# A change to a kernel

A Trainium2 kernel in raw Bass. Each change is traced through the code before it is run; then its result is given, and at the end why.

## The inputs

From the reference program:

~~~python
kernel_name = 'mk_conv_preact_d4_conv_nchw128_r2_f963cf'
~~~

The reference program's inputs, by name, type and shape:

~~~text
x: float32 [16, 64, 64, 64]
L0_conv_experts: float32 [4, 64, 64, 3, 3]
L0_conv_bias: float32 [4, 64]
L0_conv_w1: float32 [32, 64]
L0_conv_b1: float32 [32]
L0_conv_w2: float32 [4, 32]
L0_conv_b2: float32 [4]
L1_conv_w_d: float32 [64, 64, 9]
L1_conv_b_d: float32 [64]
L1_conv_w_u: float32 [64, 64, 9]
L1_conv_b_u: float32 [64]
L1_conv_w_r: float32 [64, 64, 9]
L1_conv_b_r: float32 [64]
L1_conv_w_l: float32 [64, 64, 9]
L1_conv_b_l: float32 [64]
L2_conv_qk_w: float32 [128, 64]
L2_conv_qk_b: float32 [128]
L2_conv_lepe_w: float32 [64, 1, 3, 3]
L2_conv_lepe_b: float32 [64]
L3_conv_w_d: float32 [64, 64, 9]
L3_conv_b_d: float32 [64]
L3_conv_w_u: float32 [64, 64, 9]
L3_conv_b_u: float32 [64]
L3_conv_w_r: float32 [64, 64, 9]
L3_conv_b_r: float32 [64]
L3_conv_w_l: float32 [64, 64, 9]
L3_conv_b_l: float32 [64]
~~~

## The kernel

This version passes the check below. Parts that the changes do not touch are left out, as marked.

~~~python
from contextlib import ExitStack
import concourse.bass as bass
from concourse import mybir
P = 128
B, C, H, W = 16, 64, 64, 64
HALF = 64
J = 32
GROUPS = 32
KTAPS = 9
NBLK = 5
NB = B // 2
PADJ = 2
STEPS = 63
F32 = mybir.dt.float32
F32R = mybir.dt.float32r
I32 = mybir.dt.int32
ALU = mybir.AluOpType
ACT = mybir.ActivationFunctionType
AX_X = mybir.AxisListType.X
def semaphores(nc, ctx, tag):
    taken = []
    def sem(name):
        taken.append(nc.alloc_semaphore(name=f"{tag}_{name}"))
        return taken[-1]
    def clear():
        nc.clear_and_free_semaphores(taken)
        nc.all_engine_barrier()
    ctx.callback(clear)
    return sem
def sweep_pair(nc, ctx, S, base, w_taps, biases, tag):
    def sb(name, shape, dt=F32):
        return ctx.enter_context(nc.sbuf_tensor(f"{tag}_{name}", shape, dt))
    sem = semaphores(nc, ctx, tag)
    w_raw = sb("w_raw", [P, 2, NBLK * P])
    w_hi = sb("w_hi", [P, 2, NBLK * P], F32R)
    w_lo = sb("w_lo", [P, 2, NBLK * P], F32R)
    bias = sb("bias", [P, 2])
    neg_bias = sb("neg_bias", [P, 2])
    row_b = [sb(f"row_b{p}", [P, J, NB]) for p in range(2)]
    x_hi = [sb(f"x_hi{p}", [P, J + 2 * PADJ, NB], F32R) for p in range(2)]
    x_lo = [sb(f"x_lo{p}", [P, J + 2 * PADJ, NB], F32R) for p in range(2)]
    conv = [ctx.enter_context(nc.psum_tensor(f"{tag}_conv{p}", [P, 512], F32)) for p in range(2)]
    w_zeroed = sem("w_zeroed")
    w_loaded = sem("w_loaded")
    b_loaded = sem("b_loaded")
    b_ready = sem("b_ready")
    w_hi_ready = sem("w_hi_ready")
    w_ready = sem("w_ready")
    pads_ready = sem("pads_ready")
    row_b_ready = [sem(f"row_b_ready{p}") for p in range(2)]
    conv_done = [sem(f"conv_done{p}") for p in range(2)]
    new_ready = [sem(f"new_ready{p}") for p in range(2)]
    hi_ready = [sem(f"hi_ready{p}") for p in range(2)]
    lo_ready = [sem(f"lo_ready{p}") for p in range(2)]
    def slots(p):
        return slice(base + p * NB, base + (p + 1) * NB)
    def turned(ap):
        return ap.rearrange("p j b -> p b j")
    def inner(tile):
        return turned(tile[:, PADJ:PADJ + J, :])
    def row_of(p, row):
        return S[:, slots(p), row, :]
    def sums(p):
        return turned(conv[p][:, 0:NB * J].rearrange("p (j b) -> p j b", b=NB))
    def biased(p):
        return turned(row_b[p][:, :, :])
    with nc.Block() as block:
        @block.sync
        def _(sp):
            sp.wait_ge(w_zeroed, 1)
            for k in range(2):
                blocks = w_raw[:, k, :].rearrange("p (s o c) -> p s o c", s=NBLK, o=2)
                for pi in range(2):
                    for po in range(2):
                        s0 = 1 if pi < po else 0
                        s1 = NBLK - 1 if pi > po else NBLK
                        t0 = 2 * s0 + pi - po
                        sp.dma_start(blocks[pi * HALF:(pi + 1) * HALF, s0:s1, po, :],
                                     w_taps[k][:, t0:t0 + 2 * (s1 - s0) - 1:2, :]).then_inc(w_loaded, 16)
        @block.gpsimd
        def _(pool):
            for k in range(2):
                for half in range(2):
                    pool.dma_start(bias[half * HALF:(half + 1) * HALF, k:k + 1],
                                   biases[k].rearrange("(c a) -> c a", a=1)).then_inc(b_loaded, 16)
        @block.scalar
        def _(act):
            act.wait_ge(b_loaded, 64)
            for k in range(2):
                with act.Fori(0, STEPS) as i:
                    row = act.snap(i + 1 if k == 0 else i * -1 + (STEPS - 1))
                    step = act.snap(i + (k * STEPS + 1))
                    for p in range(2):
                        act.wait_ge(hi_ready[p], step)
                        nc.scalar.activation(biased(p), row_of(p, bass.ds(row, 1)),
                                             ACT.Identity, bias=bias[:, k:k + 1]).then_inc(row_b_ready[p], 1)
        @block.vector
        def _(dve):
            nc.vector.memset(w_raw[:, :, :], 0.0).then_inc(w_zeroed, 1)
            for p in range(2):
                nc.vector.memset(x_hi[p][:, :, :].bitcast(F32), 0.0).then_inc(pads_ready, 1)
                nc.vector.memset(x_lo[p][:, :, :].bitcast(F32), 0.0).then_inc(pads_ready, 1)
            dve.wait_ge(b_loaded, 64)
            nc.vector.tensor_scalar_mul(neg_bias[:, :], bias[:, :], -1.0).then_inc(b_ready, 1)
            dve.wait_ge(pads_ready, 4)
            for p in range(2):
                nc.vector.tensor_copy(inner(x_hi[p]), row_of(p, 0)).then_inc(hi_ready[p], 1)
                dve.wait_ge(hi_ready[p], 1)
                nc.vector.tensor_tensor(inner(x_lo[p]), row_of(p, 0), inner(x_hi[p]).bitcast(F32), ALU.subtract).then_inc(lo_ready[p], 1)
            dve.wait_ge(w_loaded, 8 * 16)
            nc.vector.tensor_copy(w_hi[:, :, :], w_raw[:, :, :]).then_inc(w_hi_ready, 1)
            dve.wait_ge(w_hi_ready, 1)
            nc.vector.tensor_tensor(w_lo[:, :, :], w_raw[:, :, :], w_hi[:, :, :].bitcast(F32),
                                    ALU.subtract).then_inc(w_ready, 1)
            dve.wait_ge(b_ready, 1)
            for k in range(2):
                with dve.Fori(0, STEPS) as i:
                    row = dve.snap(i + 1 if k == 0 else i * -1 + (STEPS - 1))
                    step = dve.snap(i + (k * STEPS + 1))
                    for p in range(2):
                        new = row_of(p, bass.ds(row, 1))
                        dve.wait_ge(row_b_ready[p], step)
                        dve.wait_ge(conv_done[p], step)
                        nc.vector.scalar_tensor_tensor(
                            out=new, in0=sums(p), scalar=neg_bias[:, k:k + 1], in1=biased(p),
                            op0=ALU.max, op1=ALU.add).then_inc(new_ready[p], 1)
                        dve.wait_ge(new_ready[p], step)
                        nc.vector.tensor_scalar(inner(x_hi[p]), new, 1.0, None, ALU.mult).then_inc(hi_ready[p], 1)
                        dve.wait_ge(hi_ready[p], step + 1)
                        nc.vector.tensor_tensor(inner(x_lo[p]), new, inner(x_hi[p]).bitcast(F32), ALU.subtract).then_inc(lo_ready[p], 1)
        @block.tensor
        def _(pe):
            pe.wait_ge(w_ready, 1)
            for k in range(2):
                with pe.Fori(0, STEPS) as i:
                    step = pe.snap(i + (k * STEPS + 1))
                    for p in range(2):
                        out = conv[p][:, 0:NB * J]
                        pe.wait_ge(hi_ready[p], step)
                        for s in range(NBLK):
                            for n, w in enumerate((w_hi, w_lo)):
                                nc.tensor.matmul(out, w[:, k, s * P:(s + 1) * P], x_hi[p][:, s:s + J, :],
                                                 start=(s == 0 and n == 0), stop=False)
                        pe.wait_ge(lo_ready[p], step)
                        for s in range(NBLK):
                            mm = nc.tensor.matmul(out, w_hi[:, k, s * P:(s + 1) * P], x_lo[p][:, s:s + J, :],
                                                  start=False, stop=(s == NBLK - 1))
                        mm.then_inc(conv_done[p], 1)
def relayout(nc, ctx, S, tag):
    MOVES = [[(0, 0, 0, J), (1, 0, 0, J), (0, 1, 0, J // 2)], [(0, 1, J // 2, J), (1, 1, 0, J)]]
    sem = semaphores(nc, ctx, tag)
    moved = [sem(f"moved_{e}") for e in ("dve", "act")]
    def quarter(b, pw, ph, h0, h1):
        src = S[pw * HALF:(pw + 1) * HALF, bass.ds(b + 1, 1), :, :].rearrange("p a (h q) w -> p (a q) h w", q=2)[:, ph, h0:h1]
        dst = S[ph * HALF:(ph + 1) * HALF, bass.ds(b, 1), :, :].rearrange("p a (w q) h -> p (a q) h w", q=2)[:, pw, h0:h1]
        return dst, src
    with nc.Block() as block:
        @block.vector
        def _(dve):
            with dve.Fori(0, B) as b:
                for move in MOVES[0]:
                    nc.vector.tensor_copy(*quarter(b, *move)).then_inc(moved[0], 1)
                for m, moves in zip(moved, MOVES):
                    dve.wait_ge(m, b * len(moves) + len(moves))
        @block.scalar
        def _(act):
            with act.Fori(0, B) as b:
                for move in MOVES[1]:
                    nc.scalar.copy(*quarter(b, *move)).then_inc(moved[1], 1)
                for m, moves in zip(moved, MOVES):
                    act.wait_ge(m, b * len(moves) + len(moves))
def wait_from(eng, sem, value):
    if not isinstance(value, int) or value > 0:
        eng.wait_ge(sem, value)
CH = 4
CB = J // CH
WP = W + 2
KE = 4
HID = 32
PER_LOOP = 29
NORM_OPS = [4, 7, 10, 14]
PER = 4
TURNS = 3
GN_EPS = 1e-5
class Chain:
    def __init__(self, eng, sem):
        self.eng, self.sem, self.count, self.offset = eng, sem, 0, 0
    def step(self, instruction):
        instruction.then_inc(self.sem, 1)
        self.count += 1
        self.eng.wait_ge(self.sem, self.offset + self.count)
    def carry(self, pause):
        self.eng.tensor_tensor(pause, pause, pause, ALU.mult).then_inc(self.sem, 1)
        self.count += 1
    def mark(self, instruction):
        instruction.then_inc(self.sem, 1)
        self.count += 1
        return self.count
    def wait_for(self, mark):
        self.eng.wait_ge(self.sem, self.offset + mark)
    def turn(self, t, per_turn):
        self.offset, self.per_turn, self.start = t * per_turn, per_turn, self.count
    def leave(self, turns):
        assert self.count - self.start == self.per_turn, self.count - self.start
        self.count += (turns - 1) * self.per_turn
        self.offset = 0
NEWTON_STEPS = 11
def newton_rsqrt(eng, chain, out, guess, half_var, one_half, tmp, ready):
    for i in range(3):
        chain.step(eng.tensor_tensor(tmp, guess, guess, ALU.mult))
        chain.step(eng.tensor_tensor(tmp, tmp, half_var, ALU.mult))
        chain.step(eng.tensor_tensor(tmp, one_half, tmp, ALU.subtract))
        if i < 2:
            chain.step(eng.tensor_tensor(guess, guess, tmp, ALU.mult))
    eng.tensor_tensor(out, guess, tmp, ALU.mult).then_inc(ready, 1)
def rsqrt_guess(nc, chain, guess, half, var):
    chain.step(nc.vector.tensor_scalar(half.bitcast(I32), var.bitcast(I32), 1, None, ALU.logical_shift_right))
    chain.step(nc.vector.tensor_scalar(var, var, 0.5, None, ALU.mult))
    return nc.vector.tensor_scalar(guess.bitcast(I32), half.bitcast(I32), -1.0, float(0x5f3759df), ALU.mult, ALU.add)
def dyn_conv(nc, ctx, S, x_in, x1_out, experts, bias_k, w1, b1, w2, b2, group_avg):
    def sb(name, shape, dt=F32):
        return ctx.enter_context(nc.sbuf_tensor(f"dc_{name}", shape, dt))
    sem = semaphores(nc, ctx, "dc")
    raw = [sb(f"raw{u}", [P, J, W]) for u in range(PER)]
    xn = S[:, 0, :, :].rearrange("p a b -> p (a b)").rearrange("p (u m i w) -> p u m i w", u=2, m=2, i=CB)
    xz_hi = [sb(f"xz_hi{u}", [P, 2, CB, WP], F32R) for u in range(2)]
    xz_lo = [sb(f"xz_lo{u}", [P, 2, CB, WP], F32R) for u in range(2)]
    ex = sb("ex", [P, KE, 2 * 3, P])
    w_mix = sb("w_mix", [P, 2 * 3, P])
    w_hi = sb("w_hi", [P, 2 * 3, P], F32R)
    w_lo = sb("w_lo", [P, 2 * 3, P], F32R)
    avg = sb("avg", [P, P])
    ones = sb("ones", [HID, P])
    w1s = sb("w1s", [P, HID])
    zeros = sb("zeros", [P, W])
    bn = sb("bn", [P, 2, CH, 6])
    small = sb("small", [P, 72])
    pause = small[:, 70:71]
    b1s, h, w2s, w2h = small[0:HID, 0:1], small[0:HID, 1:2], small[0:HID, 4:8], small[0:HID, 8:12]
    b2s, bks = small[:, 12:16], small[:, 16:20]
    logit, prob, alpha, bprod = small[:, 20:24], small[:, 24:28], small[:, 28:32], small[:, 32:36]
    top, total, beff, gmean = small[:, 36:37], small[:, 37:38], small[:, 38:39], small[:, 39:40]
    stat = [small[:, 40 + 4 * i:44 + 4 * i].rearrange("p (a b) -> p a b", a=2) for i in range(3)]
    mv, me, gs = stat
    sq = small[:, 52:54]
    var = small[:, 54:56]
    guess, sq_pool, three_halves = small[:, 64:66], small[:, 66:68], small[:, 68:70]
    affine = [small[:, 56 + 4 * u:60 + 4 * u].rearrange("p (b a) -> p b a", b=2) for u in range(2)]
    conv = [ctx.enter_context(nc.psum_tensor(f"dc_conv{u}", [P, 512], F32)) for u in range(2)]
    tiny = ctx.enter_context(nc.psum_tensor("dc_tiny", [P, 512], F32))
    hid_ps, logit_ps = tiny[0:HID, 8:9], tiny[:, 16:16 + KE]
    group_ps = tiny[:, 0:4].rearrange("p (a b) -> p a b", a=2)
    consts_in, ex_zeroed, ex_in, set_up = sem("consts_in"), sem("ex_zeroed"), sem("ex_in"), sem("set_up")
    raw_in = [sem(f"raw_in{u}") for u in range(PER)]
    x1_stored, s_done = sem("x1_stored"), sem("s_done")
    xn_ready, hi_ready, lo_ready = sem("xn_ready"), sem("hi_ready"), sem("lo_ready")
    conv_done, evac_done, w_ready = sem("conv_done"), sem("evac_done"), sem("w_ready")
    me_ready, group_done, var_ready = sem("me_ready"), sem("group_done"), sem("var_ready")
    rstd_ready, affine_ready, gmean_ready = sem("rstd_ready"), sem("affine_ready"), sem("gmean_ready")
    hid_done, h_ready, w2h_ready = sem("hid_done"), sem("h_ready"), sem("w2h_ready")
    logit_done, logit_ready, prob_ready = sem("logit_done"), sem("logit_ready"), sem("prob_ready")
    dve_step, pool_step = sem("dve_step"), sem("pool_step")
    RES, INP, BOTH = slice(0, 1), slice(1, 2), slice(0, 2)
    def chunk(t, q):
        return t[:, q * CB:(q + 1) * CB, :].rearrange("p i w -> p (i w)")
    def slot_move(n, u, parity, ph, pw):
        part = slice(ph * HALF, (ph + 1) * HALF)
        dst = S[pw * HALF:(pw + 1) * HALF, bass.ds(n + 1, 1), :, :].rearrange("p a (h q) w -> p (a q) h w", q=2)[:, ph]
        src = raw[u][part, :, :].rearrange("p i (w q) -> p q i w", q=2)[:, pw]
        return dst, src, affine[parity][part, 0, RES], affine[parity][part, 1, RES]
    def cols(n):
        return INP if isinstance(n, int) and n == 0 else RES if isinstance(n, int) and n == B - 1 else BOTH
    def walk(eng, sample, chain=None, per_turn=0):
        sample(0, 0)
        sample(0, 1)
        with eng.Fori(0, TURNS) as t:
            if chain:
                chain.turn(t, per_turn)
            for k in range(2, 2 + PER):
                sample(t, k)
        if chain:
            chain.leave(TURNS)
        sample(TURNS, 2)
        sample(TURNS, 3)
    with nc.Block() as block:
        @block.sync
        def _(sp):
            def load(n, u):
                for half in range(2):
                    sp.dma_start(raw[u][half * HALF:(half + 1) * HALF, :, :],
                                 x_in[bass.ds(n, 1), :, :, half, :].rearrange("a c i w -> (a c) i w")
                                 ).then_inc(raw_in[u], 16)
            def store(n, u):
                sp.wait_ge(evac_done, n * CH + CH)
                sp.dma_start(x1_out[bass.ds(n, 1), :, :].rearrange("a p f -> (a p) f"),
                             raw[u][:, :, :].rearrange("p i w -> p (i w)")).then_inc(x1_stored, 16)
            for n in range(PER):
                load(n, n)
            with sp.Fori(0, B // PER - 1) as t:
                for u in range(PER):
                    n = t * PER + u
                    store(n, u)
                    sp.wait_ge(x1_stored, n * 16 + 16)
                    sp.wait_ge(s_done, n * 4 + 4)
                    load(n + PER, u)
            for n in range(B - PER, B):
                store(n, n % PER)
            sp.wait_ge(x1_stored, 16 * B)
        @block.gpsimd
        def _(pool):
            pool.dma_start(avg[:, :], group_avg).then_inc(consts_in, 16)
            for half in range(2):
                pool.dma_start(w1s[half * HALF:(half + 1) * HALF, :], w1).then_inc(consts_in, 16)
                pool.dma_start(bks[half * HALF:(half + 1) * HALF, :], bias_k).then_inc(consts_in, 16)
            pool.dma_start(b1s, b1.rearrange("(c a) -> c a", a=1)).then_inc(consts_in, 16)
            pool.dma_start(w2s, w2).then_inc(consts_in, 16)
            pool.dma_start(b2s, b2.rearrange("(a k) -> a k", a=1).to_broadcast([P, KE])).then_inc(consts_in, 16)
            chain = Chain(pool, pool_step)
            def rstd(r, parity, c):
                pool.wait_ge(var_ready, r + 1)
                newton_rsqrt(nc.gpsimd, chain, affine[parity][:, 0, c], guess[:, c], var[:, c], three_halves[:, c], sq_pool[:, c], rstd_ready)
            def low(n, q):
                u = q % 2
                pool.wait_ge(hi_ready, n * CH + (q + 1))
                nc.gpsimd.tensor_tensor(xz_lo[u][:, :, :, 1:W + 1], xn[:, u, :, :, :],
                                        xz_hi[u][:, :, :, 1:W + 1].bitcast(F32), ALU.subtract).then_inc(lo_ready, 1)
            def sample(t, k):
                n = t * PER + k
                low(n, 0)
                low(n, 1)
                rstd(n + 1, k % 2, cols(n))
                low(n, 2)
                low(n, 3)
            pool.wait_ge(set_up, 7)
            rstd(0, 1, INP)
            walk(pool, sample, chain, PER * NEWTON_STEPS)
            rstd(B + 1, 0, RES)
        @block.scalar
        def _(act):
            act.wait_ge(ex_zeroed, 1)
            for m, pi, po, kh in ((0, 0, 0, 1), (0, 0, 1, 0), (0, 1, 0, 2), (0, 1, 1, 1), (1, 0, 1, 2), (1, 1, 0, 0)):
                for k in range(KE):
                    act.dma_start(ex[pi * HALF:(pi + 1) * HALF, k, 3 * m:3 * m + 3, po * C:(po + 1) * C],
                                   experts[:, k, kh, :, :]).then_inc(ex_in, 16)
            def normalise(t, k, q):
                n, u, x = t * PER + k, q % 2, raw[k % PER]
                scale, shift = affine[(k + 1) % 2][:, 0, INP], affine[(k + 1) % 2][:, 1, INP]
                ev, od = slice(0, HALF), slice(HALF, P)
                act.wait_ge(affine_ready, n + 1)
                wait_from(act, lo_ready, n * CH + (q - 1))
                parts = [(slice(0, P), 0, 0, q * CB, CB), (ev, 1, 0, q * CB + 1, CB), (od, 1, 0, q * CB - 1, CB)]
                if q == 0:
                    parts[2] = (od, 1, 1, 0, CB - 1)
                    nc.scalar.activation(xn[od, u, 1, 0, :], zeros[od, :], ACT.Identity).then_inc(xn_ready, 1)
                if q == CH - 1:
                    parts[1] = (ev, 1, 0, q * CB + 1, CB - 1)
                    nc.scalar.activation(xn[ev, u, 1, CB - 1, :], zeros[ev, :], ACT.Identity).then_inc(xn_ready, 1)
                for part, m, to, at, rows in parts:
                    nc.scalar.activation(xn[part, u, m, to:to + rows, :], x[part, at:at + rows, :], ACT.Identity,
                                         bias=shift[part, :], scale=scale[part, :]).then_inc(xn_ready, 1)
            def hidden(m):
                act.wait_ge(hid_done, m + 1)
                nc.scalar.activation(h, hid_ps, ACT.Relu, bias=b1s, scale=0.5).then_inc(h_ready, 1)
            def exps(m):
                act.wait_ge(logit_ready, m + 1)
                nc.scalar.activation(prob, logit, ACT.Exp, accum_out=total).then_inc(prob_ready, 1)
            def to_slot(n, u, parity, round_):
                act.wait_ge(affine_ready, round_ + 1)
                for pw in range(2):
                    dst, src, scale, shift = slot_move(n, u, parity, 1, pw)
                    nc.scalar.activation(dst, src, ACT.Identity, bias=shift, scale=scale).then_inc(s_done, 1)
            def sample(t, k):
                n = t * PER + k
                first, last = isinstance(n, int) and n == 0, isinstance(n, int) and n == B - 1
                normalise(t, k, 1)
                normalise(t, k, 2)
                normalise(t, k, 3)
                if not last:
                    hidden(n + 1)
                if not first:
                    to_slot(n - 1, (k - 1) % PER, k % 2, n + 1)
                if not last:
                    normalise(t, k + 1, 0)
                    exps(n + 1)
            act.wait_ge(set_up, 7)
            act.wait_ge(consts_in, 8 * 16)
            hidden(0)
            normalise(0, 0, 0)
            exps(0)
            walk(act, sample)
            to_slot(B - 1, (B - 1) % PER, 0, B + 1)
        @block.tensor
        def _(pe):
            def group(r, c):
                pe.wait_ge(me_ready, r + 1)
                nc.tensor.matmul(group_ps[:, c, :], avg[:, :], me[:, c, :], start=True, stop=True).then_inc(group_done, 1)
            def hid(m):
                pe.wait_ge(gmean_ready, m + 1)
                nc.tensor.matmul(hid_ps, w1s[:, :], gmean, start=True, stop=True).then_inc(hid_done, 1)
            def logits(m):
                pe.wait_ge(w2h_ready, m + 1)
                nc.tensor.matmul(logit_ps, ones[:, :], w2h, start=True, stop=True).then_inc(logit_done, 1)
            def products_high(n, q, m):
                g, u = n * CH + q, q % 2
                if m == 0:
                    pe.wait_ge(hi_ready, g + 1)
                    wait_from(pe, evac_done, g - 1)
                    if q == 0:
                        pe.wait_ge(w_ready, n + 1)
                for dw in range(3):
                    for j, w in enumerate((w_hi, w_lo)):
                        nc.tensor.matmul(conv[u][:, :], w[:, 3 * m + dw, :], xz_hi[u][:, m, :, dw:dw + W],
                                         start=(m == dw == j == 0), stop=False)
            def products_low(n, q):
                g, u = n * CH + q, q % 2
                pe.wait_ge(lo_ready, g + 1)
                for m in range(2):
                    for dw in range(3):
                        mm = nc.tensor.matmul(conv[u][:, :], w_hi[:, 3 * m + dw, :], xz_lo[u][:, m, :, dw:dw + W],
                                              start=False, stop=(m == 1 and dw == 2))
                mm.then_inc(conv_done, 1)
            def sample(t, k):
                n = t * PER + k
                last = isinstance(n, int) and n == B - 1
                products_high(n, 0, 0)
                products_high(n, 0, 1)
                products_low(n, 0)
                group(n + 1, cols(n))
                products_high(n, 1, 0)
                products_high(n, 1, 1)
                products_low(n, 1)
                products_high(n, 2, 0)
                if not last:
                    hid(n + 1)
                products_high(n, 2, 1)
                products_low(n, 2)
                if not last:
                    logits(n + 1)
                products_high(n, 3, 0)
                products_high(n, 3, 1)
                products_low(n, 3)
            pe.wait_ge(consts_in, 8 * 16)
            pe.wait_ge(set_up, 7)
            group(0, INP)
            hid(0)
            logits(0)
            walk(pe, sample)
            group(B + 1, RES)
        @block.vector
        def _(dve):
            chain = Chain(dve, dve_step)
            marks = {}
            def input_stats(t, k, q):
                if q == 0:
                    dve.wait_ge(raw_in[k % PER], t * 32 + 32 * (k // PER + 1))
                marks["input"] = chain.mark(nc.vector.bn_stats(bn[:, 1, q, :], chunk(raw[k % PER], q)))
            def aggregate(kind, which):
                chain.wait_for(marks[kind])
                chain.carry(pause)
                chain.step(nc.vector.bn_aggr(mv[:, which, :], bn[:, which, :, :]))
            def squares(c):
                chain.step(nc.vector.tensor_tensor(sq[:, c], mv[:, c, 0], mv[:, c, 0], ALU.mult))
                nc.vector.tensor_copy(me[:, c, 0], mv[:, c, 0])
                nc.vector.tensor_tensor(me[:, c, 1], sq[:, c], mv[:, c, 1], ALU.add).then_inc(me_ready, 1)
            def group_var(r, c):
                dve.wait_ge(group_done, r + 1)
                chain.step(nc.vector.tensor_copy(gs[:, c, :], group_ps[:, c, :]))
                chain.step(nc.vector.tensor_tensor(sq[:, c], gs[:, c, 0], gs[:, c, 0], ALU.mult))
                chain.step(nc.vector.scalar_tensor_tensor(out=var[:, c], in0=gs[:, c, 1], scalar=GN_EPS, in1=sq[:, c],
                                                          op0=ALU.add, op1=ALU.subtract))
                rsqrt_guess(nc, chain, guess[:, c], sq[:, c], var[:, c]).then_inc(var_ready, 1)
            def group_affine(r, parity, c):
                dve.wait_ge(rstd_ready, r + 1)
                nc.vector.scalar_tensor_tensor(out=affine[parity][:, 1, c], in0=gs[:, c, 0], scalar=-1.0,
                                               in1=affine[parity][:, 0, c], op0=ALU.mult,
                                               op1=ALU.mult).then_inc(affine_ready, 1)
                dve.wait_ge(affine_ready, r + 1)
            def gate_mean(parity):
                nc.vector.tensor_scalar(gmean, mv[:, INP, 0], affine[parity][:, 0, INP], affine[parity][:, 1, INP],
                                        ALU.mult, ALU.add).then_inc(gmean_ready, 1)
            def to_slot(n, u, parity):
                for pw in range(2):
                    dst, src, scale, shift = slot_move(n, u, parity, 0, pw)
                    nc.vector.tensor_scalar(dst, src, scale, shift, ALU.mult, ALU.add).then_inc(s_done, 1)
            def gate_hidden(m):
                dve.wait_ge(h_ready, m + 1)
                nc.vector.tensor_scalar(w2h, w2s, h, None, ALU.mult).then_inc(w2h_ready, 1)
            def softmax_in(m):
                dve.wait_ge(logit_done, m + 1)
                chain.step(nc.vector.tensor_tensor(logit, logit_ps, b2s, ALU.add))
                chain.step(nc.vector.reduce_max(top, logit, AX_X))
                nc.vector.tensor_scalar(logit, logit, top, None, ALU.subtract).then_inc(logit_ready, 1)
            def mixing_weights(m):
                dve.wait_ge(prob_ready, m + 1)
                chain.step(nc.vector.reciprocal(total, total))
                chain.step(nc.vector.tensor_scalar(alpha, prob, total, None, ALU.mult))
            def mix(m, k):
                if k == 0:
                    added = nc.vector.tensor_scalar(w_mix[:, :, :], ex[:, 0, :, :], alpha[:, 0:1], None, ALU.mult)
                else:
                    chain.wait_for(marks["mix"])
                    added = nc.vector.scalar_tensor_tensor(out=w_mix[:, :, :], in0=ex[:, k, :, :], scalar=alpha[:, k:k + 1],
                                                           in1=w_mix[:, :, :], op0=ALU.mult, op1=ALU.add)
                marks["mix"] = chain.mark(added)
            def split_weights(m):
                wait_from(dve, conv_done, m * CH)
                chain.wait_for(marks["mix"])
                chain.step(nc.vector.tensor_copy(w_hi[:, :, :], w_mix[:, :, :]))
                nc.vector.tensor_tensor(w_lo[:, :, :], w_mix[:, :, :], w_hi[:, :, :].bitcast(F32),
                                        ALU.subtract).then_inc(w_ready, 1)
            def split_chunk(n, q):
                g, u = n * CH + q, q % 2
                dve.wait_ge(xn_ready, n * NORM_OPS[-1] + NORM_OPS[q])
                wait_from(dve, conv_done, g - 1)
                nc.vector.tensor_copy(xz_hi[u][:, :, :, 1:W + 1], xn[:, u, :, :, :]).then_inc(hi_ready, 1)
            def residual(g, u_raw, q):
                dve.wait_ge(conv_done, g + 1)
                x = chunk(raw[u_raw], q)
                nc.vector.scalar_tensor_tensor(out=x, in0=conv[q % 2][:, :], scalar=beff, in1=x,
                                               op0=ALU.add, op1=ALU.add).then_inc(evac_done, 1)
                dve.wait_ge(evac_done, g + 1)
                marks["result"] = chain.mark(nc.vector.bn_stats(bn[:, 0, q, :], x))
            def effective_bias():
                chain.step(nc.vector.tensor_tensor(bprod, bks, alpha, ALU.mult))
                chain.step(nc.vector.reduce_sum(beff, bprod, AX_X))
# ... lines 526 to 596 left out
HEADS, HD = 8, 8
QR = 8
AT_LOOP = 42
PE_TAPS = [(1, 1), (0, 1), (2, 1), (0, 0)]
DVE_TAPS = [(1, 0), (1, 2), (0, 2), (2, 0), (2, 2)]
def attention(nc, ctx, S, x1, x2, x3, consts, cos_k, sin_k, cos_q, sin_q, wqk, bqk, lepe_w, lepe_b):
    def sb(name, shape, dt=F32):
        return ctx.enter_context(nc.sbuf_tensor(f"at_{name}", shape, dt))
    sem = semaphores(nc, ctx, "at")
    xr = sb("xr", [P, J, W])
    G = sb("G", [P, J, W])
    T = sb("T", [P, J + 2, C])
# ... lines 609 to 639 left out
    bank = lambda name: ctx.enter_context(nc.psum_tensor(f"at_ps_{name}", [P, 512], F32))
# ... lines 641 to 658 left out
    RES, INP = 0, 1
    lo, hi = slice(0, HALF), slice(HALF, P)
    def walk(eng, sample, chain=None, per_turn=0):
        sample(0)
        with eng.Fori(0, B - 2) as t:
# ... lines 664 to 669 left out
    def pairs(ap):
        return ap.rearrange("p i (k e) -> p i k e", e=2)
    def table(which, b):
        return tab_k[:, which, b * 8:(b + 1) * 8, :].unsqueeze(3).to_broadcast([P, 8, J, 2])
    def angle(which, c):
        return tab_q[:, which, c * QR:(c + 1) * QR].unsqueeze(2).to_broadcast([P, QR, C])
    def bank_rows(ps):
        return ps[:, :].rearrange("p (h c) -> p h c", h=QR)
    def res_rows(c):
        return res[:, :, c * QR:(c + 1) * QR].rearrange("p c h -> p h c")
    def tap_views(t, c, out):
        kh, kw = t
        c0, c1 = (1 if kh == 0 else 0), (C - 1 if kh == 2 else C)
        return out[:, :, c0:c1], T[:, kw + c * QR:kw + (c + 1) * QR, c0 + kh - 1:c1 + kh - 1]
    def slot_move(m, g, pw):
        part = slice(g * HALF, (g + 1) * HALF)
        dst = S[pw * HALF:(pw + 1) * HALF, bass.ds(m * -1 + B, 1), :, g * 16:(g + 1) * 16].rearrange("p a h w -> p (a h) w")
        src = res[part, :, :].rearrange("p c (w q) -> p q c w", q=2)[:, pw]
        return dst, src, affine[part, 0, RES:RES + 1], affine[part, 1, RES:RES + 1]
    first = lambda m: isinstance(m, int) and m == 0
    last = lambda m: isinstance(m, int) and m == B - 1
    with nc.Block() as block:
        @block.sync
        def _(sp):
            def load_x1(m):
                sp.dma_start(xr[:, :, :].rearrange("p i w -> p (i w)"),
                             x1[bass.ds(m * -1 + (B - 1), 1), :, :].rearrange("a p f -> (a p) f")).then_inc(x1_in, 16)
            def halves(ap, m):
                return [ap[bass.ds(m * -1 + (B - 1), 1)].rearrange("a c h w -> (a c) h w")[:, :, g * J:(g + 1) * J] for g in range(2)]
            def store_x2(m):
                sp.wait_ge(x2_ready, m + 1)
                for half in range(2):
                    sp.dma_start(x2[bass.ds(m * -1 + (B - 1), 1)].rearrange("a c (i q) w -> (a c) q i w", q=2)[:, half],
                                 xr[half * HALF:(half + 1) * HALF, :, :]).then_inc(x2_stored, 16)
            load_x1(0)
            store_x2(0)
            def sample(m):
                before, after = m * 32, m + 1
                if not isinstance(m, int):
                    m = sp.snap(m)
                    before, after = sp.snap(m * 32), sp.snap(m + 1)
                if not last(m):
                    sp.wait_ge(g_ready, after)
                sp.wait_ge(x2_stored, before + 32)
                if not last(m):
                    load_x1(m + 1)
                if not first(m):
                    for q in range(2):
                        sp.wait_ge(x3_stored[q], before)
                    sp.wait_ge(s_done, before)
                for g, src in enumerate(halves(x2, m)):
                    sp.dma_start(res[g * HALF:(g + 1) * HALF, :, :], src).then_inc(res_in, 16)
                if not last(m):
                    store_x2(m + 1)
                sp.wait_ge(out_added, m * 4 + 4)
                for g in range(2):
                    for q in range(2):
                        dst = x3[bass.ds(m * -1 + (B - 1), 1), q * HALF:(q + 1) * HALF, :].rearrange(
                            "a p (i w) -> (a p) i w", i=J)[:, :, g * J:(g + 1) * J]
                        src = res[g * HALF:(g + 1) * HALF, :, :].rearrange("p (i q) w -> p q i w", q=2)[:, q]
                        sp.dma_start(dst, src).then_inc(x3_stored[q], 16)
            walk(sp, sample)
            for q in range(2):
                sp.wait_ge(x3_stored[q], 32 * B)
        @block.gpsimd
        def _(pool):
# ... lines 736 to 750 left out
            def rstd(kind, r):
                pool.wait_ge(var_ready[kind], r + 1)
                c = slice(kind, kind + 1)
                newton_rsqrt(nc.gpsimd, chain, affine[:, 0, c], guess[:, c], var[:, c], three_halves[:, c], sq_pool[:, c], rstd_ready[kind])
            def to_result(m, c):
                if c == 0:
                    pool.wait_ge(res_in, m * 32 + 32)
                pool.wait_ge(lepe_ready, m * 4 + (c + 1))
                nc.gpsimd.tensor_tensor(res_rows(c), res_rows(c), lepe[c % 2], ALU.add).then_inc(out_added, 1)
            pool.wait_ge(consts_in, 16 * 16)
            pool.wait_ge(set_up, 6)
# ... lines 762 to 771 left out
            def q_sin(m, c):
                g = m * 4 + c
                pool.wait_ge(qz_ready, g + 1)
                wait_from(pool, out_done, g)
                nc.gpsimd.tensor_tensor(qs[:, :, :], qe[c % 2][:, :, :], angle(1, c), ALU.mult).then_inc(qs_ready, 1)
# ... lines 777 to 797 left out
            def normalise(m):
                act.wait_ge(affine_ready[INP], m + 1)
                wait_from(act, kv_done, m * 4)
                nc.scalar.activation(G[:, :, :].rearrange("p (i g) w -> p g i w", g=2),
                                     xr[:, :, :].rearrange("p (g i) w -> p g i w", g=2), ACT.Identity, bias=affine[:, 1, INP:INP + 1],
                                     scale=affine[:, 0, INP:INP + 1]).then_inc(g_ready, 1)
# ... lines 804 to 814 left out
            def expand(m, c):
                g = m * 4 + c
                act.wait_ge(rz_ready, g + 1)
                wait_from(act, out_done, g)
                nc.scalar.activation(rzx[:, :, :].rearrange("p (t h) (k e) -> p t h k e", h=2, e=HD),
                                     rz[:, :, :].rearrange("p t (h k) -> p t h k", h=2).unsqueeze(4).to_broadcast([P, 4, 2, HEADS, HD]),
                                     ACT.Identity).then_inc(rzx_ready, 1)
            def first_tap(m, c):
                if c == 0:
                    act.wait_ge(kv_done, m * 4 + 4)
                wait_from(act, out_added, m * 4 + (c - 1))
                t = DVE_TAPS[0]
                out, x = tap_views(t, c, lepe[c % 2])
                w = lw[:, 3 * t[0] + t[1]:3 * t[0] + t[1] + 1]
                nc.scalar.activation(out, x, ACT.Identity, bias=lb, scale=w).then_inc(lepe_begun, 1)
            def copy_turned(m, b):
                if b == 0:
                    wait_from(act, q_done, m * 4)
                    wait_from(act, lepe_done, m * 4)
                    wait_from(act, taps_done, m * 4)
                act.wait_ge(tr_done, m * 4 + (b + 1))
                nc.scalar.copy(T[:, 1 + 8 * b:9 + 8 * b, :], bank_rows(tk_ps[b % 2])).then_inc(t_ready, 1)
            def edges(m):
                act.wait_ge(t_ready, m * 6 + 4)
                nc.scalar.copy(T[hi, 0, :], T[lo, J, :]).then_inc(t_ready, 1)
                nc.scalar.copy(T[lo, J + 1, :], T[hi, 1, :]).then_inc(t_ready, 1)
            def k_exp(m, b):
                g = m * 4 + b
                act.wait_ge(kt_ready, g + 1)
                wait_from(act, kk_ready, g - 1)
                nc.scalar.activation(ke[b % 2][:, :, :], kt[b % 2][:, :, :], ACT.Exp).then_inc(ke_ready, 1)
                act.wait_ge(ke_ready, g + 1)
                nc.scalar.activation(kt[b % 2][:, :, :], kt[b % 2][:, :, :], ACT.Relu).then_inc(kr_ready, 1)
            def to_slot(m):
                act.wait_ge(affine_ready[RES], m + 1)
                for pw in range(2):
                    dst, src, scale, shift = slot_move(m, 1, pw)
                    nc.scalar.activation(dst, src, ACT.Identity, bias=shift, scale=scale).then_inc(s_done, 8)
# ... lines 853 to 885 left out
            def group(kind, r):
                pe.wait_ge(me_ready[kind], r + 1)
                nc.tensor.matmul(group_ps[:, kind, :], avg, me[:, kind, :], start=True, stop=True).then_inc(group_done[kind], 1)
# ... lines 889 to 899 left out
            def q_chunk(m, c):
                g = m * 4 + c
                if c == 0:
                    pe.wait_ge(t_ready, m * 6 + 6)
                wait_from(pe, qr_ready, g)
                nc.tensor.matmul(q_ps[:, :], wq[:, :], T[:, 1 + c * QR:1 + (c + 1) * QR, :],
                                 start=True, stop=True).then_inc(q_done, 1)
            def tap(m, c, i):
                if i == 0:
                    wait_from(pe, lepe_ready, m * 4 + (c - 1))
                out, x = tap_views(PE_TAPS[i], c, bank_rows(out_ps[c % 2]))
                mm = nc.tensor.matmul(out, diag[:, i, :], x, start=(i == 0), stop=False)
                if i == len(PE_TAPS) - 1:
                    mm.then_inc(lepe_done, 1)
# ... lines 914 to 923 left out
            def z_spread(m, c):
                g = m * 4 + c
                pe.wait_ge(rzx_ready, g + 1)
                wait_from(pe, qz_ready, g)
                for i in range(4):
                    mm = nc.tensor.transpose(zb_ps[:, i * P:(i + 1) * P], rzx[:, i * 2:i * 2 + 2, :], ident)
                mm.then_inc(zb_done, 1)
# ... lines 931 to 956 left out
            def rotate(m):
                pe.wait_ge(ab_ready, m + 1)
                nc.tensor.matmul(rot_ps[0], rot1, ab[:, :], start=True, stop=True)
                nc.tensor.matmul(rot_ps[1], rot2, ab[:, :], start=True, stop=True)
                nc.tensor.matmul(ks_ps, same_j, ks, start=True, stop=True).then_inc(rot_done, 1)
# ... lines 962 to 1020 left out
        def _(dve):
            chain = Chain(dve, dve_step)
            marks = {}
            def part_stats(kind, x, q):
                nc.vector.bn_stats(bn[:, kind, q, :], x).then_inc(dve_step, 1)
                chain.count += 1
            def stats(kind):
# ... lines 1028 to 1032 left out
                nc.vector.tensor_copy(me[:, c, 0], mv[:, c, 0])
                nc.vector.tensor_tensor(me[:, c, 1], sq[:, c], mv[:, c, 1], ALU.add).then_inc(me_ready[kind], 1)
            def group_var(kind, r):
                c = slice(kind, kind + 1)
# ... lines 1037 to 1039 left out
                chain.step(nc.vector.scalar_tensor_tensor(out=var[:, c], in0=gs[:, c, 1], scalar=GN_EPS, in1=sq[:, c],
                                                          op0=ALU.add, op1=ALU.subtract))
                rsqrt_guess(nc, chain, guess[:, c], sq[:, c], var[:, c]).then_inc(var_ready[kind], 1)
            def group_affine(kind, r):
                c = slice(kind, kind + 1)
                dve.wait_ge(rstd_ready[kind], r + 1)
                nc.vector.scalar_tensor_tensor(out=affine[:, 1, c], in0=gs[:, c, 0], scalar=-1.0,
                                               in1=affine[:, 0, c], op0=ALU.mult, op1=ALU.mult).then_inc(affine_ready[kind], 1)
            def add_x1(m):
                dve.wait_ge(x1_in, m * 16 + 16)
                nc.vector.tensor_tensor(xr[:, :, :], xr[:, :, :],
                                        S[:, bass.ds(m * -1 + (B - 1), 1), :, :].rearrange("p a w i -> p i (a w)"),
                                        ALU.add).then_inc(x2_ready, 1)
            def input_stats(m, q):
                if q == 0:
                    dve.wait_ge(x2_ready, m + 1)
                part_stats(INP, xr[:, q * 8:(q + 1) * 8, :].rearrange("p i w -> p (i w)"), q)
            def result_stats(m, q):
                if q == 0:
                    dve.wait_ge(out_added, m * 4 + 4)
                part_stats(RES, res[:, q * 16:(q + 1) * 16, :].rearrange("p i w -> p (i w)"), q)
            def to_slot(m):
                group_affine(RES, m)
                dve.wait_ge(affine_ready[RES], m + 1)
                for pw in range(2):
                    dst, src, scale, shift = slot_move(m, 0, pw)
                    nc.vector.tensor_scalar(dst, src, scale, shift, ALU.mult, ALU.add).then_inc(s_done, 8)
            def k_bias(m, b):
                g = m * 4 + b
                dve.wait_ge(k_done, g + 1)
                wait_from(dve, kv_done, g - 1)
                nc.vector.tensor_tensor(kt[b % 2][:, :, :], tk_ps[b % 2][:, :].rearrange("p (i j) -> p i j", i=8),
                                        bk[:, :].unsqueeze(1).to_broadcast([P, 8, W]), ALU.add).then_inc(kt_ready, 1)
            def k_elu(m, b):
                g = m * 4 + b
                k = kt[b % 2]
                dve.wait_ge(kr_ready, g + 1)
                nc.vector.scalar_tensor_tensor(out=k[:, :, :], in0=ke[b % 2][:, :, :], scalar=1.0, in1=k[:, :, :],
                                               op0=ALU.min, op1=ALU.add).then_inc(kk_ready, 1)
            def k_cos(m, b):
                g = m * 4 + b
# ... lines 1081 to 1088 left out
            def q_elu(m, c):
                g = m * 4 + c
                q = qe[c % 2]
                dve.wait_ge(qr_ready, g + 1)
                nc.vector.scalar_tensor_tensor(out=q[:, :, :], in0=q[:, :, :], scalar=1.0, in1=qr[c % 2][:, :, :],
                                               op0=ALU.min, op1=ALU.add).then_inc(qq_ready, 1)
            def z_eps(m, c):
                dve.wait_ge(z_done, m * 4 + (c + 1))
                marks["z"] = chain.mark(nc.vector.tensor_scalar(rz[:, :, :], zt_ps, 1e-6, None, ALU.add))
            def z_inverse(m, c):
                chain.wait_for(marks["z"])
                nc.vector.reciprocal(rz[:, :, :], rz[:, :, :]).then_inc(rz_ready, 1)
            def q_scale(m, c):
                g = m * 4 + c
                q = qe[c % 2]
                dve.wait_ge(zb_done, g + 1)
                nc.vector.tensor_tensor(q[:, :, :], q[:, :, :], bank_rows(zb_ps), ALU.mult).then_inc(qz_ready, 1)
            def q_cos(m, c):
                g = m * 4 + c
                dve.wait_ge(qz_ready, g + 1)
                nc.vector.tensor_tensor(qr[c % 2][:, :, :], qe[c % 2][:, :, :], angle(0, c), ALU.mult).then_inc(qc_ready, 1)
            def tap(m, c, i):
# ... lines 1111 to 1115 left out
                else:
                    chain.wait_for(marks["tap"])
                done = nc.vector.scalar_tensor_tensor(out=out, in0=x, scalar=w, in1=out, op0=ALU.mult, op1=ALU.add)
                if i < len(DVE_TAPS) - 1:
                    marks["tap"] = chain.mark(done)
                else:
                    done.then_inc(taps_done, 1)
            def lepe_sum(m, c):
                g = m * 4 + c
                dve.wait_ge(taps_done, g + 1)
                dve.wait_ge(out_done, g + 1)
                nc.vector.tensor_tensor(lepe[c % 2], lepe[c % 2], bank_rows(out_ps[c % 2]), ALU.add).then_inc(lepe_ready, 1)
            def weights(m):
                dve.wait_ge(rot_done, m + 1)
                chain.step(nc.vector.tensor_copy(ks, ks_ps))
                nc.vector.tensor_scalar(km[:, :], mask[:, 0:P:HD], ks, None, ALU.mult).then_inc(km_ready, 1)
                for i in range(2):
                    nc.vector.tensor_tensor(kvw[:, i, :].rearrange("p (g e) -> p g e", g=2),
                                            rot_ps[i].unsqueeze(1).to_broadcast([P, 2, W]),
                                            mask.rearrange("p (g e) -> p g e", g=2), ALU.mult).then_inc(kvw_ready, 1)
            def kv_out(m):
                dve.wait_ge(kv_done, m * 4 + 4)
                chain.step(nc.vector.tensor_copy(ks, ksp_ps))
                nc.vector.tensor_copy(ab[:, :], ab_ps[:, 0:W]).then_inc(ab_ready, 1)
# ... lines 1140 to 1227 left out
            for i, t in enumerate(PE_TAPS):
                w = lw[:, 3 * t[0] + t[1]:3 * t[0] + t[1] + 1]
                nc.vector.tensor_scalar(diag[:, i, :], ident, w, None, ALU.mult).then_inc(set_up, 1)
            add_x1(0)
            for q in range(4):
# ... lines 1233 to 1242 left out
def attention_constants():
    import numpy as np
    p = np.arange(P)
    j, g = p % HALF, p // HALF
    avg = (j[:, None] // 2 == j[None] // 2) * 0.25
    ident = np.eye(P)
    mask = (g[:, None] == g[None]) * (j[:, None] // HD == j[None] // HD) / float(H * W)
    rot1, rot2 = np.zeros((P, P)), np.zeros((P, P))
    for d in range(W):
        for out in (d, d + HALF):
# ... lines 1253 to 1257 left out
            rot2[HALF + d, out] = 1
    same_j = j[:, None] == j[None]
    mats = np.stack([avg, ident, mask, rot1, rot2, same_j], 1).astype(np.float32)
    theta = (1.0 / np.float32(10000.0) ** (np.arange(W // 2, dtype=np.float32) / np.float32(W // 2))).astype(np.float32)
    angles = np.arange(H, dtype=np.float32)[:, None] * theta
    i, gg = np.arange(J) // 2, np.arange(J) % 2
    h_k = 2 * (i + 16 * gg)[None, :] + g[:, None]
    h_q = 32 * g[:, None] + np.arange(J)[None, :]
    ak = angles[h_k]
    aq = angles[h_q, (j // 2)[:, None]]
    f = lambda a: np.ascontiguousarray(a.astype(np.float32))
    return f(mats), f(np.cos(ak)), f(np.sin(ak)), f(np.cos(aq)), f(np.sin(aq))
BUFS = 4
def x3_loads(nc, x3, x3_buf, loaded):
    with nc.Block() as block:
        @block.sync
        def _(sp):
            for n in range(BUFS):
                sp.dma_start(x3_buf[n][:, :, :].rearrange("p i w -> p (i w)"), x3[n]).then_inc(loaded[n], 16)
def final_sum(nc, ctx, S, x3, out, x3_buf, loaded):
    out_buf = [ctx.enter_context(nc.sbuf_tensor(f"fs_out{u}", [P, J, W], F32)) for u in range(BUFS)]
# ... lines 1279 to 1281 left out
    PARTS = [[(0, 0), (1, 0), (0, 1)], [(1, 1)]]
    COUNT = 3
    def walk(eng, sample):
        for u in range(BUFS):
            sample(u, 0, u)
        with eng.Fori(0, B // BUFS - 1) as t:
            for u in range(BUFS):
                sample(t * BUFS + (u + BUFS), t + 1, u)
    def part_sum(which, eng, n, u, half, parity):
        rows = slice(half * 16, half * 16 + 16)
        src, dst = slice(parity * HALF, (parity + 1) * HALF), slice(half * HALF, (half + 1) * HALF)
        eng.tensor_tensor(out_buf[u][dst, :, :].rearrange("p (i q) w -> p q i w", q=2)[:, parity],
                          x3_buf[u][src, rows, :],
                          S[src, bass.ds(n, 1), :, rows].rearrange("p a w i -> p i (a w)"),
                          ALU.add).then_inc(added[which], COUNT // len(PARTS[which]))
    with nc.Block() as block:
        @block.sync
        def _(sp):
            with sp.Fori(0, B // BUFS - 1) as t:
                for u in range(BUFS):
                    n = t * BUFS + u
                    summed = sp.snap(n * COUNT + COUNT)
                    sp.wait_ge(added[0], summed)
                    sp.wait_ge(added[1], summed)
                    sp.dma_start(x3_buf[u][:, :, :].rearrange("p i w -> p (i w)"),
                                 x3[bass.ds(n + BUFS, 1)].rearrange("a p f -> (a p) f")).then_inc(loaded[u], 16)
        @block.scalar
        def _(act):
            with act.Fori(0, B // BUFS) as t:
                for u in range(BUFS):
                    n = t * BUFS + u
                    summed = act.snap(n * COUNT + COUNT)
                    act.wait_ge(added[0], summed)
                    act.wait_ge(added[1], summed)
                    for half in range(2):
                        act.dma_start(out[bass.ds(n, 1), :, half * J:(half + 1) * J, :].rearrange("a c h w -> (a c) (h w)"),
                                      out_buf[u][half * HALF:(half + 1) * HALF, :, :].rearrange("p h w -> p (h w)")
                                      ).then_inc(stored[u], 16)
            for u in range(BUFS):
                act.wait_ge(stored[u], 32 * (B // BUFS))
        @block.vector
        def _(dve):
            def sample(n, t, u):
                dve.wait_ge(loaded[u], t * 16 + 16)
                wait_from(dve, stored[u], t * 32)
                for half, parity in PARTS[0]:
                    part_sum(0, nc.vector, n, u, half, parity)
            walk(dve, sample)
        @block.gpsimd
        def _(pool):
            def sample(n, t, u):
                pool.wait_ge(loaded[u], t * 16 + 16)
                wait_from(pool, stored[u], t * 32)
                for half, parity in PARTS[1]:
                    part_sum(1, nc.gpsimd, n, u, half, parity)
            walk(pool, sample)
def build(nc, a, out):
    x1 = nc.dram_tensor("x1_scratch", [B, P, J * W], F32, kind="Internal").ap()
    x2 = nc.dram_tensor("x2_scratch", [B, C, H, W], F32, kind="Internal").ap()
    x3 = nc.dram_tensor("x3_scratch", [B, P, J * W], F32, kind="Internal").ap()
    with ExitStack() as whole:
        S = whole.enter_context(nc.sbuf_tensor("S", [P, B + 1, H, J], F32))
# ... lines 1344 to 1359 left out
        x3_buf = [whole.enter_context(nc.sbuf_tensor(f"x3_buf{u}", [P, J, W], F32)) for u in range(BUFS)]
        loaded = [nc.alloc_semaphore(name=f"x3_loaded{u}") for u in range(BUFS)]
# ... lines 1362 to 1379 left out
def kernel(**inputs):
# ... lines 1381 to 1384 left out
    aps = {k: nc.dram_tensor(k, v.shape, mybir.dt.from_np(v.dtype), kind="ExternalInput").ap() for k, v in arrays.items()}
    out = nc.dram_tensor("out", [B, C, H, W], F32, kind="ExternalOutput").ap()
# ... lines 1387 to 1390 left out
~~~

## The check

Each version is built for the chip and then run in the instruction-level simulator with its race detector on. The run must end, and the outputs must be finite and agree with the reference within bounds. A version can fail by a data race, a semaphore race, a deadlock, NaN or inf, wrong values, a read of memory that it has not written, or a refusal by the build. The simulator fills memory that was never written with NaN and refuses most reads of bytes that still belong to an earlier tile.

## Change 1, to the kernel above

~~~diff
--- before.py
+++ after.py
@@ -91,7 +91,7 @@
                     row = act.snap(i + 1 if k == 0 else i * -1 + (STEPS - 1))
                     step = act.snap(i + (k * STEPS + 1))
                     for p in range(2):
-                        act.wait_ge(hi_ready[p], step)
+                        act.wait_ge(new_ready[p], step)
                         nc.scalar.activation(biased(p), row_of(p, bass.ds(row, 1)),
                                              ACT.Identity, bias=bias[:, k:k + 1]).then_inc(row_b_ready[p], 1)
         @block.vector
@@ -99,11 +99,12 @@
             nc.vector.memset(w_raw[:, :, :], 0.0).then_inc(w_zeroed, 1)
             for p in range(2):
                 nc.vector.memset(x_hi[p][:, :, :].bitcast(F32), 0.0).then_inc(pads_ready, 1)
-                nc.vector.memset(x_lo[p][:, :, :].bitcast(F32), 0.0).then_inc(pads_ready, 1)
+                nc.vector.memset(x_lo[p][:, :, :].bitcast(F32), 0.0).then_inc(new_ready[p], 1)
             dve.wait_ge(b_loaded, 64)
             nc.vector.tensor_scalar_mul(neg_bias[:, :], bias[:, :], -1.0).then_inc(b_ready, 1)
-            dve.wait_ge(pads_ready, 4)
+            dve.wait_ge(pads_ready, 2)
             for p in range(2):
+                dve.wait_ge(new_ready[p], 1)
                 nc.vector.tensor_copy(inner(x_hi[p]), row_of(p, 0)).then_inc(hi_ready[p], 1)
                 dve.wait_ge(hi_ready[p], 1)
                 nc.vector.tensor_tensor(inner(x_lo[p]), row_of(p, 0), inner(x_hi[p]).bitcast(F32), ALU.subtract).then_inc(lo_ready[p], 1)
@@ -121,12 +122,11 @@
                         new = row_of(p, bass.ds(row, 1))
                         dve.wait_ge(row_b_ready[p], step)
                         dve.wait_ge(conv_done[p], step)
-                        nc.vector.scalar_tensor_tensor(
-                            out=new, in0=sums(p), scalar=neg_bias[:, k:k + 1], in1=biased(p),
-                            op0=ALU.max, op1=ALU.add).then_inc(new_ready[p], 1)
-                        dve.wait_ge(new_ready[p], step)
-                        nc.vector.tensor_scalar(inner(x_hi[p]), new, 1.0, None, ALU.mult).then_inc(hi_ready[p], 1)
+                        for out, done in ((inner(x_hi[p]), hi_ready[p]), (new, new_ready[p])):
+                            nc.vector.scalar_tensor_tensor(out=out, in0=sums(p), scalar=neg_bias[:, k:k + 1], in1=biased(p),
+                                                           op0=ALU.max, op1=ALU.add).then_inc(done, 1)
                         dve.wait_ge(hi_ready[p], step + 1)
+                        dve.wait_ge(new_ready[p], step + 1)
                         nc.vector.tensor_tensor(inner(x_lo[p]), new, inner(x_hi[p]).bitcast(F32), ALU.subtract).then_inc(lo_ready[p], 1)
         @block.tensor
         def _(pe):
@@ -137,6 +137,7 @@
                     for p in range(2):
                         out = conv[p][:, 0:NB * J]
                         pe.wait_ge(hi_ready[p], step)
+                        pe.wait_ge(new_ready[p], step)
                         for s in range(NBLK):
                             for n, w in enumerate((w_hi, w_lo)):
                                 nc.tensor.matmul(out, w[:, k, s * P:(s + 1) * P], x_hi[p][:, s:s + J, :],
~~~

### Trace

1. The diff, hunk by hunk.
 - Scalar engine in `sweep_pair`: the wait before the `row_b[p]` write moves from `hi_ready[p]` to `new_ready[p]`, same value `step`.
 - Vector set-up: the `x_lo[p]` memset now increments `new_ready[p]`, and `pads_ready` is awaited at 2. A wait `new_ready[p] >= 1` is added before the first `x_hi` copy.
 - Vector loop: the chain "write `new`, wait, scale into `x_hi`" becomes two `scalar_tensor_tensor` instructions from `sums(p)` and `biased(p)`. The first writes `inner(x_hi[p])` (F32R) and increments `hi_ready[p]`. The second writes `new` and increments `new_ready[p]`. Both are awaited at `step + 1`.
 - Tensor engine: a wait `new_ready[p] >= step` is added before the matmuls.

2. Semaphore counts. `pads_ready` receives one increment per `x_hi` memset, so 2 in all, and is awaited at 2. `new_ready[p]` is 1 after the `x_lo` memset, 2 after loop step 1, s+1 after step s. `hi_ready[p]` is 1 after the copy and also s+1 after step s. `lo_ready[p]` keeps its old count: 1, then s+1. At the middle, step 63 (k=0, i=62) leaves `new_ready` = 64; step 64 (k=1, i=0) needs 64. The last step is 62 + 64 = 126, whose vector waits need 127 and get 127. Every wait value is reachable.

3. Does a cycle arise? At step 1 the scalar engine needs `new_ready` = 1, from the memset. The tensor engine needs `hi_ready`, `new_ready` and `lo_ready` = 1, all from set-up, plus `w_ready`. The vector engine then needs `row_b_ready` = 1 and `conv_done` = 1, and raises the counts to 2. Step s always depends only on counts from s-1, so the circuit advances for both p.

4. Could different increments meet one wait? All increments of `new_ready[p]` come from the vector queue. The memset's is consumed by the vector's own `dve.wait_ge(new_ready[p], 1)` long before the loop's first increment. After that, each increment is followed by `dve.wait_ge(new_ready[p], step + 1)`. No second engine contributes, so each value has a single source. `hi_ready[p]` has the same shape.

5. Padding initialisation. `x_hi` pads are covered by `pads_ready` at 2 before either copy. Is the `x_lo` memset ordered before the inner subtract writes and before the tensor engine's pad reads? `dve.wait_ge(new_ready[p], 1)` precedes that p's copy and subtract, and the subtract raises `lo_ready[p]` to 1. The tensor engine reads `x_lo[p]` only after `pe.wait_ge(lo_ready[p], step)`, so it follows the memset through that link.

6. Earlier start on the scalar engine. At step 1 it may now read row 1 of S before the vector engine reads row 0. Both are reads, and no instruction of this block writes S before the loop. The vector engine's own row-0 read has no wait on S's producer in this block, so S is filled before it; the callers in `scnn` are left out. `bias` is still covered by `act.wait_ge(b_loaded, 64)`.

7. `row_b[p]` reuse. At step s+1 the scalar engine overwrites `row_b[p]` after `new_ready[p] >= s+1`. Two vector instructions of step s read it: the `x_hi` one and the `new` one. The second is named by the wait. What about the first? It is issued earlier on the same vector queue. The Trainium skill's PSUM page calls the vector queue strict FIFO, and its VectorE page says the next operation does not start until the previous one's pipeline empties. Its stale-read warning is about a later instruction of that same engine reading freshly written bytes; here the hazard is a finished read followed by another engine's write. The first instruction has consumed all its inputs before the second can complete and increment. The second also streams 256 elements per partition. This overwrite is ordered.

8. PSUM `conv[p]`. The first instruction and the second both read the bank holding `conv[p]`. The tensor engine's `start=True` matmul of step s+1 now waits `hi_ready[p] >= s+1` and also `new_ready[p] >= s+1`. With `hi_ready` alone the second read would be exposed to the overwrite; the added line `pe.wait_ge(new_ready[p], step)` covers it. The vector reads begin after `conv_done[p] >= s`, attached to the group's last matmul. Each `conv` tensor is `[P, 512]` F32, one 2 KiB bank, so the other p lies in a different bank.

9. `x_hi` and `x_lo` overwrite. The `x_hi` write at step s follows `conv_done[p] >= s`, so all fifteen matmuls of that step have read both operands. The subtract needs `new` and `x_hi` complete: the pair of waits at `step + 1` supplies both, as a same-engine read after write requires.

10. Does either new instruction corrupt the other's input? The first writes `x_hi[p]`, the second S's row. Inputs are `conv[p]`, `neg_bias`, `row_b[p]`; nothing overlaps. The scalar engine's read of the old row finished before `row_b_ready[p] >= step`, so writing `new` is safe. At the turn, step 64 reads row 62, written in step 62, while the last write was row 63 in step 63; `new_ready` = 64 covers both.

11. Operand legality. One tensor input is in PSUM and one in SBUF, within the one-PSUM-input rule. `inner(x_hi[p])` is `[P, 8, 32]`, the shape of `sums(p)` and `biased(p)`, and each holds 256 elements per partition. The F32R output lies in SBUF, and the value is rounded on write by an arithmetic instruction. Names `out` and `done` are local to the vector function, and the tensor function has its own `out`.

12. Values. Before, `x_hi` was the F32R form of `new * 1.0`. Now it is the F32R form of `max(conv, -bias) + (row + bias)`, the same fp32 result computed internally. `x_lo` remains `new - x_hi`, so the high and low parts still sum to `new`.

13. Weighing. No certain or schedule-dependent fault emerges. The riskiest access is the scalar engine's overwrite of `row_b[p]` behind `new_ready` alone; queue order on the vector engine plus `act.wait_ge(new_ready[p], step)` closes it. The PSUM overwrite is closed by the added tensor wait. Small residual doubts are the F32R output of `scalar_tensor_tensor` and how the detector credits the earlier reader. The forecast is a pass.

Verdict before the run: it passes the check (chance of passing: 89 in 100).

### Result

The version passed the check. It also gave the right result on a Trainium2 chip.

## Why change 1 passed

A near version failed with a data race:

~~~text
PsumBankConflict: PSUM bank conflict (core 0): PE WRITE(L1du_conv0) and the earlier DVE READ(L1du_conv0) both use PSUM bank 0, partitions 0-31, and nothing orders them: the earlier instruction is DVE instruction #795 and engine PE is only synchronized with DVE instructions through #794.
[cut]
~~~

From that version to this one:

~~~diff
--- before.py
+++ after.py
@@ -92,5 +92,5 @@
                     step = act.snap(i + (k * STEPS + 1))
                     for p in range(2):
-                        act.wait_ge(hi_ready[p], step)
+                        act.wait_ge(new_ready[p], step)
                         nc.scalar.activation(biased(p), row_of(p, bass.ds(row, 1)),
                                              ACT.Identity, bias=bias[:, k:k + 1]).then_inc(row_b_ready[p], 1)
@@ -100,9 +100,10 @@
             for p in range(2):
                 nc.vector.memset(x_hi[p][:, :, :].bitcast(F32), 0.0).then_inc(pads_ready, 1)
-                nc.vector.memset(x_lo[p][:, :, :].bitcast(F32), 0.0).then_inc(pads_ready, 1)
+                nc.vector.memset(x_lo[p][:, :, :].bitcast(F32), 0.0).then_inc(new_ready[p], 1)
             dve.wait_ge(b_loaded, 64)
             nc.vector.tensor_scalar_mul(neg_bias[:, :], bias[:, :], -1.0).then_inc(b_ready, 1)
-            dve.wait_ge(pads_ready, 4)
+            dve.wait_ge(pads_ready, 2)
             for p in range(2):
+                dve.wait_ge(new_ready[p], 1)
                 nc.vector.tensor_copy(inner(x_hi[p]), row_of(p, 0)).then_inc(hi_ready[p], 1)
                 dve.wait_ge(hi_ready[p], 1)
@@ -126,5 +127,5 @@
                                                            op0=ALU.max, op1=ALU.add).then_inc(done, 1)
                         dve.wait_ge(hi_ready[p], step + 1)
-                        dve.wait_ge(new_ready[p], step)
+                        dve.wait_ge(new_ready[p], step + 1)
                         nc.vector.tensor_tensor(inner(x_lo[p]), new, inner(x_hi[p]).bitcast(F32), ALU.subtract).then_inc(lo_ready[p], 1)
         @block.tensor
@@ -137,4 +138,5 @@
                         out = conv[p][:, 0:NB * J]
                         pe.wait_ge(hi_ready[p], step)
+                        pe.wait_ge(new_ready[p], step)
                         for s in range(NBLK):
                             for n, w in enumerate((w_hi, w_lo)):
~~~

Each step now runs two `scalar_tensor_tensor` instructions, and both read `sums(p)`, the bank of `conv[p]`. The first raises `hi_ready[p]`, the second `new_ready[p]`. After step s, `hi_ready[p]` = s+1 vouches only for the first read. The next group's `start=True` matmul overwrites the bank, so it must also wait for the second read; `pe.wait_ge(new_ready[p], step)` does that.

The near version lacked that line. Its message says PE is synchronized with DVE only through #794 while the read is #795: likely the `x_hi` and `new` instructions of one step. In the kernel before the change there was one reader of the bank, and `hi_ready[p]` was raised by a later instruction that waited for `new_ready[p]`.

The memset's `then_inc(new_ready[p], 1)` makes the count s+1 after step s. Without it, a wait at `step` = 1 would find 0 and the first trip could never start. The same count lets `act.wait_ge(new_ready[p], step)` hold back the `row_b[p]` overwrite until both readers are done.

The deciding rule comes from the message and the Trainium skill's PSUM page: two engines' accesses to one bank and quadrant must be ordered by a semaphore.

The trace in hindsight. The forecast was right. Step 8 decided it: it said that `hi_ready` alone would leave the second read exposed, and named the added PE wait, which is what the near version's message shows. No step's conclusion is found false, but one ground of step 7 is overstated: the VectorE page adds that a next operation which is not held starts earlier, and by that page's model the second instruction here, whose operands start in the same quadrants as the first's, is not held. The order of step 7 rests on the strict FIFO queue. The counts recompute: 64 after step 63, 126 as the last `step`, 127 in the last vector waits, fifteen matmuls per group, 256 elements per partition. Step 6 rested partly on left-out callers for the filling of S. The pass settles the two doubts of step 13: the F32R output was accepted, and the `row_b[p]` reuse behind `new_ready[p]` drew no complaint. A `row_b[p]` race behind `hi_ready[p]` in the near version is not in the printed part of its message.

To carry over. When one reader of a PSUM bank is split into two instructions with separate semaphores, check that the engine which overwrites the bank waits for the later reader, and that this semaphore's count is already high enough for the first trip.
